# A change to a kernel

A Trainium2 kernel in raw Bass. Each change is traced through the code before it is run; then its result is given, and at the end why.

## The inputs

From the reference program:

~~~python
kernel_name = 'mk_hybrid_d2_jaxref_r8_0e72be'
~~~

The reference program's inputs, by name, type and shape:

~~~text
L0_attn_a_query: float32 [2, 1024, 256]
L0_attn_a_w_q: float32 [256, 2048]
L0_attn_a_b_q: float32 [2048]
L0_attn_a_w_k: float32 [256, 2048]
L0_attn_a_b_k: float32 [2048]
L0_attn_a_w_v: float32 [256, 2048]
L0_attn_a_b_v: float32 [2048]
L0_attn_a_w_o: float32 [2048, 256]
L0_attn_a_b_o: float32 [256]
L0_attn_b_Wk: float32 [256, 256]
L0_attn_b_Wv: float32 [256, 256]
L0_attn_b_Wo: float32 [256, 256]
L0_attn_b_ln_gamma: float32 [256]
L0_attn_b_ln_beta: float32 [256]
L0_ffn_w_gate_up: float32 [2048, 256]
L0_ffn_w_proj: float32 [256, 1024]
L1_attn_a_Wq: float32 [256, 256]
L1_attn_a_Wk: float32 [64, 256]
L1_attn_a_Wv: float32 [64, 256]
L1_attn_a_Wo: float32 [256, 256]
L1_attn_b_Wq: float32 [2048, 256]
L1_attn_b_Wk: float32 [2048, 256]
L1_attn_b_Wv: float32 [2048, 256]
L1_attn_b_Wo: float32 [256, 2048]
L1_ffn_SU_ug: float32 [256]
L1_ffn_SU_dp: float32 [1024]
L1_ffn_Wscale_ug: float32 [2048]
L1_ffn_Wscale_dp: float32 [256]
L1_ffn_W_up: float32 [1024, 256]
L1_ffn_W_gate: float32 [1024, 256]
L1_ffn_W_down: float32 [256, 1024]
~~~

## The kernel

This version passes the check below. Parts that the changes do not touch are left out, as marked.

~~~python
from contextlib import ExitStack
import concourse.bass as bass
from concourse import mybir
F32 = mybir.dt.float32
F32R = mybir.dt.float32r
BF16 = mybir.dt.bfloat16
ALU = mybir.AluOpType
ACT = mybir.ActivationFunctionType
AX = mybir.AxisListType
P = 128
BATCH, SEQ, D = 2, 1024, 256
TOK = BATCH * SEQ
NT = TOK // P
QT = SEQ // P
DC = D // P
LN_EPS = 1e-5
FLT_EPS = 2.0 ** -23
FF = 1024
FC = FF // P
HEADS = 16
DH = 128
BIG = 1e30
RAW = 12 * DH + 2 * D + 6
class Scope:
    def __init__(self, nc, name):
        self.nc, self.name, self.ctx, self.sems = nc, name, ExitStack(), []
    def __enter__(self):
        self.ctx.__enter__()
        return self
    def __exit__(self, *a):
        return self.ctx.__exit__(*a)
    def sb(self, name, shape, dt=F32):
        return self.ctx.enter_context(self.nc.sbuf_tensor(f"{self.name}_{name}", shape, dt))
    def ps(self, name, shape, dt=F32):
        return self.ctx.enter_context(self.nc.psum_tensor(f"{self.name}_{name}", shape, dt))
    def sem(self, name):
        self.sems.append(self.nc.alloc_semaphore(f"{self.name}_{name}"))
        return self.sems[-1]
    def clear(self):
        for sem in self.sems:
            self.nc.gpsimd.sem_clear(sem)
            self.nc.release_semaphore(sem)
    def block(self):
        self.ctx.callback(self.clear)
        return self.ctx.enter_context(self.nc.Block())
def layer_norm(nc, name, src, dst, consts, gamma_beta=None):
    split = isinstance(dst, list)
    with Scope(nc, name) as s:
# ... lines 49 to 58 left out
        low_done = s.sem("low")
        block = s.block()
        @block.vector
        def _(dve):
# ... lines 63 to 71 left out
            def normalise(g):
                if g >= 2:
                    dve.wait_ge(turn_done, g - 1)
                for j in range(GT):
                    t = g * GT + j
                    nc.vector.tensor_scalar(xn[g % 2][:, j, :], src[:, t, :], mv[:, t, 0:1], rstd[:, t:t + 1],
                                            ALU.subtract, ALU.mult).then_inc(xn_done, 1)
            normalise(0)
            for g in range(NG):
                if g < NG - 1:
                    normalise(g + 1)
                for c in range(DC if split else 0):
                    cols = slice(g * GT * P, (g + 1) * GT * P)
                    dve.wait_ge(copy_done, g * DC + (c + 1))
                    nc.vector.tensor_tensor(dst[1][:, c, cols], turned[g % 2][c][:, :],
                                            dst[0][:, c, cols].bitcast(F32), ALU.subtract).then_inc(low_done, 1)
        @block.scalar
        def _(act):
            act.wait_ge(mv_done, NT)
            nc.scalar.activation(std[:, :], mv[:, :, 1], ACT.Sqrt, bias=consts["eps"][:, 0:1]).then_inc(std_done, 1)
            for g in range(NG):
                act.wait_ge(turn_done, g + 1)
                for c in range(DC):
                    out = (dst[0] if split else dst)[:, c, g * GT * P:(g + 1) * GT * P]
                    if gamma_beta is None:
                        op = nc.scalar.activation(out, turned[g % 2][c][:, :], ACT.Copy)
                    else:
                        op = nc.scalar.activation(out, turned[g % 2][c][:, :], ACT.Identity,
                                                  scale=gamma_beta[:, c:c + 1],
                                                  bias=gamma_beta[:, DC + c:DC + c + 1])
                    op.then_inc(copy_done, 1)
        @block.tensor
        def _(pe):
            for g in range(NG):
                if g >= 2:
                    pe.wait_ge(low_done if split else copy_done, (g - 1) * DC)
                pe.wait_ge(xn_done, g * GT + GT)
                for c in range(DC):
                    for j in range(GT):
# ... lines 111 to 117 stand in the diff
    NPAIR = BATCH * HEADS // 2
    NHALF = BATCH * HEADS
# ... lines 120 to 122 left out
    with Scope(nc, name) as s:
        raw = s.sb("raw", [P, RAW])
# ... lines 125 to 145 left out
        if alibi:
            slope = [s.sb(f"slope{i}", [P, SEQ]) for i in range(2)]
# ... lines 148 to 153 stand in the diff
        slope_in = [s.sem(f"slope_in{i}") for i in range(2)]
        prep_done, wh_done, wl_done = s.sem("prep_done"), s.sem("wh_done"), s.sem("wl_done")
        full, high_done, low_done, o_out = s.sem("full"), s.sem("high_done"), s.sem("low_done"), s.sem("o_out")
# ... lines 157 to 160 left out
        block = s.block()
        def others(U):
# ... lines 163 to 174 left out
            elif n + 1 < NHALF:
                out += {1: [("q", n + 1, 0)], 3: [("k", n + 1, 0)], 4: [("q", n + 1, 1)],
                        5: [("k", n + 1, 1)]}.get(u, [])
                if m + 1 < NPAIR and n % PER_B < PER_B - 2:
# ... lines 179 to 184 stand in the diff
                out.append((kind, at, g))
            return out
# ... lines 187 to 191 left out
        for U in range(-1, LAST):
            order += turns(U) + others(U)
# ... lines 194 to 200 stand in the diff
            else:
                low_no[x] = len(low_no) + 1
        wsteps = [(m, x) for m in range(NPAIR)
                  for x in ["qk0", "v", "qk1", "o"] + (["bv"] if out_bias is not None and m < NPAIR // 2 else [])]
# ... lines 205 to 207 left out
        def bank(x):
            return A[pos[x] % 4]
        def ready(eng, x):
            if x[0] == "o":
                eng.wait_ge(o_out, out_no[x])
            else:
                eng.wait_ge(low_done, low_no[x])
        def at(U):
            return U % (2 * QT)
        QK = {e: slice(e * 4 * DH, (e + 1) * 4 * DH) for e in range(2)}
        WV = slice(8 * DH, 12 * DH)
        WO = slice(12 * DH, 12 * DH + 2 * D)
# ... lines 220 to 222 left out
        def _(sp):
            def load(m):
                if m > 0:
                    sp.wait_ge(wl_done, w_no[m - 1, "o"])
# ... lines 227 to 232 stand in the diff
                h = n % HEADS
                sp.dma_start(slope[n % 2][:, :], slopes[h:h + 1, :].broadcast_to([P, SEQ])
                             ).then_inc(slope_in[n % 2], 16)
            load(0)
            sp.dma_start(cap[:, :], cap_dram).then_inc(cap_in, 16)
            if out_bias is not None:
                sp.dma_start(bsum[:, :], out_bias).then_inc(cap_in, 16)
            if alibi:
                load_slope(0)
# ... lines 242 to 247 stand in the diff
        @block.gpsimd
        def _(pool):
            pool.wait_ge(cap_in, 32 if out_bias is not None else 16)
            def prescale(m):
                pool.wait_ge(raw_in, 16 * (m + 1))
                for e in range(2):
                    cols = raw[:, e * 4 * DH:e * 4 * DH + 2 * DH]
                    nc.gpsimd.tensor_scalar(cols, cols, SC, None, ALU.mult).then_inc(prep_done, 1)
                nc.gpsimd.tensor_scalar(bqk[m % 2][:, 0:2], raw[:, BQK:BQK + 2], SC, None,
                                        ALU.mult).then_inc(prep_done, 1)
                nc.gpsimd.tensor_copy(bqk[m % 2][:, 2:4], raw[:, BQK + 2:BQK + 4]).then_inc(prep_done, 1)
            def low(m, what):
                pool.wait_ge(wh_done, w_no[m, what])
                if what == "bv":
                    src = raw[:, BV:BV + 2].unsqueeze(2).broadcast_to([P, 2, P])
                    dst, hi = bvT[L][:, :, :], bvT[H][:, :, :]
                elif what == "v":
                    src, dst, hi = raw[:, WV], wv[L].rearrange("p c n -> p (c n)"), wv[H].rearrange("p c n -> p (c n)")
                elif what == "o":
                    src = raw[:, WO]
                    dst, hi = (wo[m % 2][x].rearrange("p e n -> p (e n)") for x in (L, H))
                else:
                    e = int(what[2])
                    src, dst, hi = raw[:, QK[e]], wqk[e][L][:, :], wqk[e][H][:, :]
                nc.gpsimd.tensor_tensor(dst, src, hi.bitcast(F32), ALU.subtract).then_inc(wl_done, 1)
            def inverse_std(b):
                pool.wait_ge(mv_done, (b + 1) * QT)
                nc.gpsimd.tensor_scalar(vare[:, :], mv[:, :, 1], LN_EPS, None, ALU.add).then_inc(vare_done, 1)
# ... lines 276 to 278 left out
            def take(x):
                if x[0] == "o":
# ... lines 281 to 286 left out
                    nc.gpsimd.tensor_tensor(X[:, t:t + 2, :], X[:, t:t + 2, :], part[(i - 1) % 2][:, :, :],
                                            ALU.add).then_inc(added, 1)
# ... lines 289 to 321 left out
        def _(pe):
# ... lines 323 to 348 left out
            def use(x):
                kind, n, i = x
# ... lines 351 to 368 left out
                elif kind == "v":
# ... lines 370 to 373 left out
                    for j in range(2):
                        t = 2 * i + j
                        for c in range(DC):
# ... lines 377 to 382 stand in the diff
                        mm = product(out[:, 0:D], [bvT[p][:, e, :] for p in (H, L)],
                                     [wo[n % 2][p][:, e, :] for p in (H, L)], start=(e == 0), stop=(e == 1))
                elif kind == "pv":
# ... lines 386 to 403 left out
            for U in range(-1, LAST):
                if 0 <= U < NU:
                    scores(U)
                for x in turns(U) + others(U):
                    if pos[x] >= 4:
                        ready(pe, order[pos[x] - 4])
                    (turn if x[0] == "t" else use)(x).then_inc(full, 1)
        @block.scalar
        def _(act):
            def split(m, what):
# ... lines 414 to 422 left out
                nc.scalar.activation(out, src, ACT.Copy).then_inc(wh_done, 1)
            def high(x):
                kind, n, i = x
                src = bank(x)[:, :]
                act.wait_ge(full, pos[x] + 1)
# ... lines 428 to 445 left out
                nc.scalar.activation(out, src, ACT.Copy).then_inc(high_done, 1)
            def scaled_out(x):
                _, n, g = x
                i = out_no[x]
                act.wait_ge(full, pos[x] + 1)
# ... lines 451 to 454 left out
                nc.scalar.activation(part[(i - 1) % 2][:, 0, :], bank(x)[:, 0:D], ACT.Copy, scale=rinv[:, c:c + 1])
                nc.scalar.activation(part[(i - 1) % 2][:, 1, :], bank(x)[:, D:2 * D], ACT.Copy,
                                     scale=rinv[:, c + 1:c + 2]).then_inc(o_out, 1)
            def exp(U):
                u = U % QT
                end = (u + 1) * P
                act.wait_ge(nmin_done, U + 1)
# ... lines 462 to 467 stand in the diff
            for U in range(0, LAST + 1):
# ... lines 469 to 475 stand in the diff
                for x in turns(U):
# ... lines 477 to 482 stand in the diff
                        split(m, "qk0")
# ... lines 484 to 491 left out
        def _(dve):
            def stat(b, j):
                nc.vector.bn_stats(stats[:, j, :], X[:, b * QT + j, :]).then_inc(stat_done, 1)
# ... lines 495 to 498 left out
            def normalise(b, j):
                dve.wait_ge(rstd_done, b + 1)
                nc.vector.tensor_scalar(xn[:, j, :], X[:, b * QT + j, :], mv[:, j, 0:1], rstd[:, j:j + 1],
                                        ALU.subtract, ALU.mult).then_inc(xn_done, 1)
            def low(x):
                kind, n, i = x
                src = bank(x)[:, :]
                if kind == "c":
                    dve.wait_ge(full, pos[x] + 1)
                    if n > 0:
# ... lines 509 to 514 stand in the diff
                    w = "qk".index(kind)
                    dst = (q, k)[w][n % 2]
                    cols = slice(i * 512, (i + 1) * 512)
                    nc.vector.scalar_tensor_tensor(dst[L][:, cols], src[:, :], bqk[m % 2][:, 2 * w + e:2 * w + e + 1],
                                                   dst[H][:, cols].bitcast(F32), ALU.add,
                                                   ALU.subtract).then_inc(low_done, 1)
                    return
                if kind == "x":
                    c, g = divmod(i, 2)
                    hi, lo = (XT[p][:, c, g * 512:(g + 1) * 512] for p in (H, L))
                elif kind == "v":
                    hi, lo = (V[n % 2][p][:, 2 * i:2 * i + 2, :].rearrange("p t n -> p (t n)") for p in (H, L))
                elif kind == "pv":
                    hi, lo, src = aT[i % 2][H][:, :], aT[i % 2][L][:, :], src[:, 0:2 * P]
                else:
                    u = n % QT
                    nb = min(4, u + 1 - 4 * i)
# ... lines 532 to 537 stand in the diff
                dve.wait_ge(score_done, U + 1)
                if alibi:
# ... lines 540 to 544 left out
                    src, add = prob[u % 4][:, 0:end], slope[n % 2][:, 0:end]
                else:
                    src, add = S[u % 2][:, 0:end], cap[:, SEQ - end:SEQ]
                nc.vector.tensor_tensor_reduce(out=src, in0=src, in1=add, scale=1.0, scalar=FAR, op0=ALU.add,
# ... lines 549 to 559 left out
            dve.wait_ge(cap_in, 32 if out_bias is not None else 16)
            for U in range(0, LAST + 1):
# ... lines 562 to 566 left out
                    smallest(U)
                for x in turns(U):
# ... lines 569 to 574 stand in the diff
                    if u == 0:
                        moments(1)
# ... lines 577 to 654 stand in the diff
    N = GT * P
    with Scope(nc, name) as s:
# ... lines 657 to 664 left out
        hT = [[s.sb(f"hT{i}{p}", [P, FC, N], F32R) for p in "hl"] for i in range(2)]
        gate = [s.ps(f"gate{i}", [P, N]) for i in range(2)]
        upp = [s.ps(f"up{i}", [P, N]) for i in range(2)]
        yp = [s.ps(f"y{i}", [P, 2 * D]) for i in range(2)]
        xp = [s.ps(f"xp{i}", [P, N]) for i in range(DC)]
        gu_done, y_done, xt_done = s.sem("gu_done"), s.sem("y_done"), s.sem("xt_done")
        sil_done, high_done, xh_done = s.sem("sil_done"), s.sem("high_done"), s.sem("xh_done")
        h_done, low_done, xl_done = s.sem("h_done"), s.sem("low_done"), s.sem("xl_done")
        stat_done, mv_done, xn_done, y_out = s.sem("stat"), s.sem("mv"), s.sem("xn"), s.sem("y_out")
        vare_done, rstd_done = s.sem("vare"), s.sem("rstd")
        if rms:
            sq = [s.sb(f"sq{i}", [P, N]) for i in range(2)]
            acc = [s.sb(f"acc{i}", [P, N]) for i in range(2)]
            msq = s.sb("msq", [P, GT])
            inv = s.sb("inv", [P, GT])
# ... lines 680 to 685 stand in the diff
            def product(out, terms, start, stop):
                for x, (lhs, rhs) in enumerate(terms):
                    mm = nc.tensor.matmul(out, lhs, rhs, start=start and x == 0, stop=stop and x == len(terms) - 1)
                return mm
            def gate_up(g, f):
                n = g * FC + f
# ... lines 692 to 704 left out
            def project(g, s):
# ... lines 706 to 709 left out
                for f in range(4 * half, 4 * half + 4):
                    if t == 0:
                        pe.wait_ge(low_done, FC * g + f + 1)
# ... lines 713 to 719 left out
            def turn(g, c):
# ... lines 721 to 725 left out
                for j in range(GT):
                    mm = nc.tensor.transpose(xp[c][:, j * P:(j + 1) * P], xn[:, j, c * P:(c + 1) * P],
                                             consts["ident"][:, :])
                mm.then_inc(xt_done, 1)
            def sums(g):
                pe.wait_ge(acc_done, FC * (g + 1))
                if g + 1 < NG:
                    pe.wait_ge(xl_done, DC * (g + 1) + 1)
                for j in range(GT):
                    mm = nc.tensor.matmul(ssp[:, j:j + 1], acc[g % 2][:, j * P:(j + 1) * P], consts["ones"][:, 0:1],
                                          start=(j == 0), stop=True, skip_group_check=True)
                mm.then_inc(ss_done, 1)
            turn(0, 0)
# ... lines 739 to 744 stand in the diff
                        gate_up(g, f)
                    if g >= 1:
                        project(g - 1, f)
                    if rms and g >= 1 and f == 2:
# ... lines 749 to 753 left out
        def _(act):
# ... lines 755 to 760 left out
            def high(g, f):
                n = g * FC + f
# ... lines 763 to 765 left out
                nc.scalar.activation(hT[g % 2][H][:, f, :], hf[f % 2][:, :], ACT.Copy).then_inc(high_done, 1)
                if rms:
                    if n >= 2:
                        act.wait_ge(acc_done, n - 1)
                    nc.scalar.activation(sq[f % 2][:, :], hf[f % 2][:, :], ACT.Square).then_inc(sq_done, 1)
# ... lines 771 to 776 stand in the diff
                for f in range(FC):
                    silu(g, f)
                    if g or f:
                        high(*divmod(g * FC + f - 1, FC))
                    if g + 1 < NG and f in (5, 6):
                        x_high(g + 1, f - 5)
            high(NG - 1, FC - 1)
        @block.gpsimd
        def _(pool):
            def inverse_std(g):
                pool.wait_ge(mv_done, GT * (g + 1))
                nc.gpsimd.tensor_scalar(vare[:, :], mv[:, :, 1], LN_EPS, None, ALU.add).then_inc(vare_done, 1)
# ... lines 789 to 791 left out
            def accumulate(g, f):
# ... lines 793 to 799 left out
                else:
                    pool.wait_ge(acc_done, n)
                    nc.gpsimd.tensor_tensor(a[:, :], a[:, :], sq[f % 2][:, :], ALU.add).then_inc(acc_done, 1)
            def inverse_rms(g):
                pool.wait_ge(msq_done, g + 1)
# ... lines 805 to 810 stand in the diff
                        accumulate(*divmod(g * FC + f - 1, FC))
                    if g + 1 < NG and f == 1:
                        inverse_std(g + 1)
                    if rms and g >= 1 and f == 3:
                        inverse_rms(g - 1)
        @block.vector
        def _(dve):
            def stat(g, j):
                nc.vector.bn_stats(stats[:, j, :], X[:, g * GT + j, :]).then_inc(stat_done, 1)
# ... lines 820 to 823 left out
            def normalise(g, tiles):
# ... lines 825 to 827 left out
                for j in tiles:
                    nc.vector.tensor_scalar(xn[:, j, :], X[:, g * GT + j, :], mv[:, j, 0:1], rstd[:, j:j + 1],
                                            ALU.subtract, ALU.mult).then_inc(xn_done, 1)
            def x_low(g, c):
                dve.wait_ge(xh_done, DC * g + c + 1)
                nc.vector.tensor_tensor(XT[g % 2][L][:, c, :], xp[c][:, :], XT[g % 2][H][:, c, :].bitcast(F32),
                                        ALU.subtract).then_inc(xl_done, 1)
            def multiply(g, f):
                n = g * FC + f
                dve.wait_ge(sil_done, n + 1)
                if n >= 2:
                    dve.wait_ge(low_done, n - 1)
                    if rms:
                        dve.wait_ge(sq_done, n - 1)
                nc.vector.tensor_tensor(hf[f % 2][:, :], sil[f % 2][:, :], upp[f % 2][:, :],
                                        ALU.mult).then_inc(h_done, 1)
            def low(g, f):
                dve.wait_ge(high_done, g * FC + f + 1)
                nc.vector.tensor_tensor(hT[g % 2][L][:, f, :], hf[f % 2][:, :], hT[g % 2][H][:, f, :].bitcast(F32),
                                        ALU.subtract).then_inc(low_done, 1)
            def mean_square(g):
                dve.wait_ge(ss_done, g + 1)
                nc.vector.tensor_scalar(msq[:, :], ssp[:, :], 1.0 / FF, FLT_EPS, ALU.mult,
                                        ALU.add).then_inc(msq_done, 1)
# ... lines 852 to 871 left out
            for g in range(NG + 1):
                for f in range(FC):
# ... lines 874 to 889 left out
                    add = scaled_add if rms else plain_add
# ... lines 891 to 895 left out
def hadamard_weights(nc, name, consts, io, w1, w2):
    with Scope(nc, name) as s:
        NCOL = 512
# ... lines 899 to 904 left out
        full = [s.sb(f"full{i}", [P, NCOL]) for i in range(2)]
        high_done, low_done, half_done = s.sem("high"), s.sem("low"), s.sem("half")
        acc = [s.ps(f"acc{i}", [P, NCOL]) for i in range(2)]
        w_in, dn_in, fold, mixed, done = (s.sem(x) for x in ("w_in", "dn_in", "fold", "mixed", "done"))
        block = s.block()
# ... lines 910 to 912 left out
        def _(sp):
            sp.dma_start(wdn[0][:, :, :], io["dn1"]).then_inc(dn_in, 16)
            sp.dma_start(wug[:, :, :], io["ug1"]).then_inc(w_in, 16)
            sp.dma_start(had[:, :, :], io["had"]).then_inc(w_in, 16)
            sp.dma_start(sc1[:, :], io["sc1"]).then_inc(w_in, 16)
            sp.dma_start(sc2[:, :], io["sc2"]).then_inc(w_in, 16)
            sp.dma_start(su[:, :], io["su"]).then_inc(w_in, 16)
# ... lines 920 to 974 left out
        def _(act):
            for k in range(n1 + n2):
                act.wait_ge(done, k + 1)
                nc.scalar.activation(place(w1[0], w2[0], k), full[k % 2][:, :], ACT.Copy).then_inc(high_done, 1)
        @block.gpsimd
        def _(pool):
            fold_chunks(pool)
            for k in range(n1 + n2):
                pool.wait_ge(high_done, k + 1)
                nc.gpsimd.tensor_tensor(place(w1[1], w2[1], k), full[k % 2][:, :],
                                        place(w1[0], w2[0], k).bitcast(F32), ALU.subtract).then_inc(low_done, 1)
def rotary_features(nc, name, XT, jobs, table):
    with Scope(nc, name) as s:
        N = 512
        cs = s.sb("cs", [P, 2, SEQ])
        w_sb = []
        for k, (dst, w_dram, M, tiles) in enumerate(jobs):
# ... lines 992 to 997 left out
        block = s.block()
        work = [(k, m, n) for k, job in enumerate(jobs) for m in range(job[3]) for n in range(TOK // N)]
        @block.sync
        def _(sp):
            sp.dma_start(cs[:, :, :], table).then_inc(w_in, 16)
            for k, job in enumerate(jobs):
                sp.dma_start(w_sb[k][:, :, :, :], job[1]).then_inc(w_in, 16)
        @block.tensor
        def _(pe):
            pe.wait_ge(w_in, 16 * (1 + len(jobs)))
            for i, (k, m, n) in enumerate(work):
                M = jobs[k][2]
                if i >= 2:
                    pe.wait_ge(mul_done, 2 * (i - 1))
                for v, bank in enumerate((pa, pb)):
                    for c in range(DC):
                        mm = nc.tensor.matmul(bank[i % 2][0:M, :], w_sb[k][:, v, c, m * M:(m + 1) * M],
                                              XT[:, c, n * N:(n + 1) * N], start=(c == 0), stop=(c == DC - 1))
                mm.then_inc(pe_done, 1)
        @block.vector
        def _(dve):
            dve.wait_ge(w_in, 16 * (1 + len(jobs)))
            for i, (k, m, n) in enumerate(work):
                M, pos = jobs[k][2], n * N % SEQ
                dve.wait_ge(pe_done, i + 1)
                if i >= 2:
                    dve.wait_ge(add_done, i - 1)
                nc.vector.tensor_tensor(ta[i % 2][0:M, :], pa[i % 2][0:M, :], cs[0:M, 0, pos:pos + N],
                                        ALU.mult).then_inc(mul_done, 1)
                nc.vector.tensor_tensor(tb[i % 2][0:M, :], pb[i % 2][0:M, :], cs[0:M, 1, pos:pos + N],
                                        ALU.mult).then_inc(mul_done, 1)
        @block.gpsimd
        def _(pool):
            for i, (k, m, n) in enumerate(work):
                dst, M = jobs[k][0], jobs[k][2]
                pool.wait_ge(mul_done, 2 * (i + 1))
                nc.gpsimd.tensor_tensor(dst[0:M, m, n * N:(n + 1) * N], ta[i % 2][0:M, :], tb[i % 2][0:M, :],
                                        ALU.add).then_inc(add_done, 1)
def project_tokens(nc, name, XT, w_dram, width, put):
    with Scope(nc, name) as s:
        w = s.sb("w", [P, DC, width])
        acc = [s.ps(f"acc{i}", [P, width]) for i in range(4)]
        w_in, pe_done, out_done = s.sem("w_in"), s.sem("pe"), s.sem("out")
        block = s.block()
        @block.sync
        def _(sp):
            sp.dma_start(w[:, :, :], w_dram).then_inc(w_in, 16)
        @block.tensor
        def _(pe):
            pe.wait_ge(w_in, 16)
            for t in range(NT):
                if t >= 4:
                    pe.wait_ge(out_done, t - 3)
                for c in range(DC):
                    mm = nc.tensor.matmul(acc[t % 4][:, :], XT[:, c, t * P:(t + 1) * P], w[:, c, :],
                                          start=(c == 0), stop=(c == DC - 1))
                mm.then_inc(pe_done, 1)
        @block.vector
        def _(dve):
            for t in range(NT):
                dve.wait_ge(pe_done, t + 1)
                put(t, acc[t % 4]).then_inc(out_done, 1)
def turn(nc, name, src, dst, consts, to_features):
    with Scope(nc, name) as s:
        bank = [s.ps(f"bank{i}", [P, 4 * P]) for i in range(4)]
        pe_done, out_done = s.sem("pe"), s.sem("out")
        block = s.block()
# ... lines 1065 to 1070 left out
        def _(pe):
            for i, (c, g) in enumerate(work):
                if i >= 4:
                    pe.wait_ge(out_done, i - 3)
                for j in range(4):
                    t = 4 * g + j
                    mm = nc.tensor.transpose(bank[i % 4][:, j * P:(j + 1) * P],
                                             tok(src, c, t) if to_features else feat(src, c, t), consts["ident"][:, :])
                mm.then_inc(pe_done, 1)
        @block.scalar
        def _(act):
            for i, (c, g) in enumerate(work):
                act.wait_ge(pe_done, i + 1)
                if to_features:
                    out = dst[:, c, g * 4 * P:(g + 1) * 4 * P]
                    nc.scalar.activation(out, bank[i % 4][:, :], ACT.Copy).then_inc(out_done, 1)
                else:
                    nc.scalar.activation(dst(c, g), bank[i % 4][:, :].rearrange("p (t n) -> p t n", n=P),
                                         ACT.Copy).then_inc(out_done, 1)
TERMS = [(0, 3), (1, 2), (2, 1)]
NROW = 48
def grouped_attention(nc, name, X, XT, consts, io):
# ... lines 1093 to 1097 left out
    with Scope(nc, name) as o:
        AO = o.sb("AO", [P, NT, D])
        Vx = o.sb("Vx", [P, NT, NKV, 32])
        with Scope(nc, name + "p") as p:
# ... lines 1102 to 1108 left out
                def _(pool):
                    nc.gpsimd.memset(Vx[:, :, :, HD:32], 0.0).then_inc(zd, 1)
                    pool.wait_ge(zd, 1)
                    nc.gpsimd.memset(Vx[:, :, :, HD:HD + 1], 1.0).then_inc(zd, 1)
# ... lines 1113 to 1115 left out
            with Scope(nc, name + "s") as s:
                N = 2048
                rem = [s.sb(f"rem{i}", [P, N]) for i in range(3)]
                part = [s.sb(f"part{i}", [P, 3, N], BF16) for i in range(3)]
                cast_done, rem_done, stored = s.sem("cast"), s.sem("rem"), s.sem("stored")
# ... lines 1121 to 1123 left out
                def _(act):
                    for k in range(3):
                        for i, (src, m, M) in enumerate(work):
                            if k:
                                act.wait_ge(rem_done, 3 * (k - 1) + i + 1)
                            x = rem[i][0:M, :] if k else src[0:M, m, :]
                            nc.scalar.activation(part[i][0:M, k, :], x, ACT.Copy).then_inc(cast_done, 1)
                @block.vector
                def _(dve):
                    for k in range(2):
                        for i, (src, m, M) in enumerate(work):
                            dve.wait_ge(cast_done, 3 * k + i + 1)
                            x = rem[i][0:M, :] if k else src[0:M, m, :]
                            nc.vector.tensor_tensor(rem[i][0:M, :], x, part[i][0:M, k, :],
                                                    ALU.subtract).then_inc(rem_done, 1)
                @block.sync
                def _(sp):
                    for k in range(3):
                        for i, (src, m, M) in enumerate(work):
                            sp.wait_ge(cast_done, 3 * k + i + 1)
                            if i == 2:
                                sp.dma_start(ks[k], part[i][0:M, k, :]).then_inc(stored, 16)
                                continue
                            for t in range(TOK // 512):
                                sp.dma_start(qs[k, 4 * m:4 * m + 4, :, t], part[i][:, k, t * 512:(t + 1) * 512]
                                             ).then_inc(stored, 16)
                    sp.wait_ge(stored, 16 * (3 + 3 * 2 * (TOK // 512)))
        with Scope(nc, name + "m") as s:
# ... lines 1152 to 1238 left out
            def _(sp):
                for h in range(NH):
                    n, _, _, qh = place(h)
                    for x in range(3):
                        sp.wait_ge(split_done, 5 * h + 2 * x + 1)
                        for g in range(2):
                            row = g * ROWS + NROW + x
                            sp.dma_start(Q[n % SLOTS][row:row + 1, qh, 2 * g:2 * g + 2, :]
                                         .rearrange("o s (t n) -> o (s t) n", n=P),
                                         mpart[8 * g:8 * g + 8, x, :]).then_inc(max_in, 16)
            @block.tensor
            def _(pe):
                def item(x):
                    kind, h, r = x
# ... lines 1253 to 1332 left out
            def _(dve):
                for x in items:
                    kind, h, r = x
# ... lines 1336 to 1397 left out
            def _(sp):
                sp.dma_start(masks[:, :], io["chunk"]).then_inc(m_in, 16)
                sp.dma_start(hm[:, :, :], io["hm"]).then_inc(m_in, 16)
# ... lines 1401 to 1430 left out
            def _(pool):
                def tile(t, slot):
                    pool.wait_ge(ab_done, t * NP + NP)
                    for j in range(NC):
                        for q in range(NCH):
                            pool.wait_ge(w_done, t * NS + (j * NCH + q + 1))
                            nc.gpsimd.tensor_tensor(WB[q][:, :], W[q][j % 2][:, :], AB[slot][q][:, j, 1, :],
                                                    ALU.add).then_inc(wb_done, 1)
                with pool.Fori(0, QT // 2) as i:
                    for slot in range(2):
                        tile(i * 2 + slot, slot)
# ... lines 1442 to 1517 left out
        block = s.block()
        @block.sync
        def _(sp):
            for dst, tile in zip(kept, tiles):
                sp.dma_start(dst, tile.rearrange("p c n -> p (c n)").bitcast(F32)).then_inc(kept_done, 16)
# ... lines 1523 to 1525 left out
        block = s.block()
        @block.sync
        def _(sp):
            sp.wait_ge(sem, value)
# ... lines 1530 to 1533 left out
        block = s.block()
        @block.sync
        def _(sp):
            for src, tile in zip(kept, tiles):
                sp.dma_start(tile.rearrange("p c n -> p (c n)").bitcast(F32), src).then_inc(back_in, 16)
    scope.ctx.callback(scope.clear)
    return back_in
def program(nc, io, out):
    with Scope(nc, "all") as s:
        X = s.sb("X", [P, NT, D])
# ... lines 1544 to 1546 left out
        group = s.sb("group", [P, P], BF16)
        gamma_beta = s.sb("gamma_beta", [P, 2 * DC])
        minus_half = s.sb("minus_half", [P, NT])
        consts = {"gamma_beta": gamma_beta, "ident": ident, "eps": eps, "ones": ones, "group": group,
                  "minus_half": minus_half}
        with Scope(nc, "load") as l:
# ... lines 1553 to 1555 left out
            def _(sp):
                sp.dma_start(X[:, :, :], io["x"]).then_inc(x_in, 16)
                sp.dma_start(ident[:, :], io["ident"]).then_inc(x_in, 16)
                sp.dma_start(group[:, :], io["group"]).then_inc(x_in, 16)
                sp.dma_start(gamma_beta[:, :], io["gamma_beta"]).then_inc(x_in, 16)
                sp.wait_ge(x_in, 64)
            @block.gpsimd
            def _(pool):
                nc.gpsimd.memset(eps[:, 0:1], LN_EPS).then_inc(made, 1)
                nc.gpsimd.memset(eps[:, 1:2], FLT_EPS).then_inc(made, 1)
                nc.gpsimd.memset(ones[:, :], 1.0).then_inc(made, 1)
# ... lines 1567 to 1579 stand in the diff
                delta_rule(nc, "dr3", X, XT, consts, io)
            ffn(nc, "ff4", X, consts, w1, w2, True)
        with Scope(nc, "s5") as o:
            XT = o.sb("XT", [P, DC, TOK])
            layer_norm(nc, "ln5", X, XT, consts)
            grouped_attention(nc, "ga5", X, XT, consts, io)
        kept = [nc.dram_tensor(f"kept{i}", (P, n), F32, kind="Internal").ap()
                for i, n in enumerate((DC * 2 * FF, DC * 2 * FF, FC * D, FC * D))]
        with Scope(nc, "hada") as t:
            w1 = parts(t, "w1", [P, DC, 2 * FF])
            w2 = parts(t, "w2", [P, FC, D])
# ... lines 1591 to 1595 left out
        with Scope(nc, "back") as t:
            w1 = parts(t, "w1", [P, DC, 2 * FF])
            w2 = parts(t, "w2", [P, FC, D])
            back_in = fetch_weights(nc, t, "fetch", kept, w1 + w2)
            ffn(nc, "ff8", X, consts, w1, w2, False, (back_in, 16 * 4))
        with Scope(nc, "save") as l:
# ... lines 1602 to 1604 left out
            def _(sp):
                sp.dma_start(out, X[:, :, :]).then_inc(saved, 16)
                sp.wait_ge(saved, 16)
def kernel(**inputs):
# ... lines 1609 to 1615 left out
    def chunks(w):
        return w.reshape(-1, P, w.shape[-1]).transpose(1, 0, 2)
    def pack(wq, wk, wv, wo, bq, bk, bv):
# ... lines 1619 to 1630 left out
    slopes = np.array([start * start ** i for i in range(HEADS)], f32)
# ... lines 1632 to 1649 left out
    def rope(width):
        inv = (1.0 / f32(10000.0) ** (np.arange(width // 2, dtype=f32) / f32(width // 2))).astype(f32)
        ang = np.arange(SEQ, dtype=f32)[None, :] * inv[np.arange(P) % (width // 2)][:, None]
        sign = np.where(np.arange(P) % width < width // 2, -1.0, 1.0).astype(f32)[:, None]
# ... lines 1654 to 1657 left out
    def rotary(w, width, order=slice(None)):
# ... lines 1659 to 1691 left out
    io = {k: nc.dram_tensor(f"in_{k}", v.shape, _mybir.dt.from_np(v.dtype), kind="ExternalInput").ap()
# ... lines 1693 to 1698 left out
~~~

## The check

Each version is built for the chip and then run in the instruction-level simulator with its race detector on. The run must end, and the outputs must be finite and agree with the reference within bounds. A version can fail by a data race, a semaphore race, a deadlock, NaN or inf, wrong values, a read of memory that it has not written, or a refusal by the build. The simulator fills memory that was never written with NaN and refuses most reads of bytes that still belong to an earlier tile.

## Change 1, to the kernel above

~~~diff
--- before.py
+++ after.py
@@ -111,7 +111,7 @@
                         mm = nc.tensor.transpose(turned[g % 2][c][:, j * P:(j + 1) * P],
                                                  xn[g % 2][:, j, c * P:(c + 1) * P], consts["ident"][:, :])
                 mm.then_inc(turn_done, 1)
-def causal_attention(nc, name, X, consts, pack, cap_dram, slopes=None, out_bias=None):
+def causal_attention(nc, name, X, consts, pack, cap_dram, slopes=None, out_bias=None, ternary=None):
     alibi = slopes is not None
     CLIP = 1024.0
     H, L = 0, 1
@@ -148,6 +148,14 @@
         if out_bias is not None:
             bsum = s.sb("bsum", [P, D])
             bvT = [s.sb(f"bvT{p}", [P, 2, P], F32R) for p in "hl"]
+        if ternary is not None:
+            t_src, t_out = ternary
+            NTERN = len(t_src)
+            traw = s.sb("traw", [P, 512])
+            twb, tmag, tsc, tup = (s.sb(f"t{x}", [P, 512], BF16) for x in ("wb", "mag", "sc", "up"))
+            tdn = tmag
+            traw_in, tcast_done, tmag_done = s.sem("traw_in"), s.sem("tcast_done"), s.sem("tmag_done")
+            tstep, tern_done = s.sem("tstep"), s.sem("tern_done")
         S = [s.ps(f"S{i}", [P, SEQ]) for i in range(2)]
         A = [s.ps(f"A{i}", [P, 4 * P]) for i in range(4)]
         raw_in, cap_in = s.sem("raw_in"), s.sem("cap_in")
@@ -179,6 +187,8 @@
                     out += {3: [("v", m + 1, 2 * (n % 2))], 7: [("v", m + 1, 2 * (n % 2) + 1)]}.get(u, [])
             if out_bias is not None and n < PER_B and n % 2 == 0 and u == 0:
                 out.append(("c", m, 0))
+            if ternary is not None and u == 7 and n < NTERN:
+                out.append(("w", n, 0))
             kind, g = ("pv", "o")[u % 2], (u - 4) // 2 % 4
             at = n if u >= 4 else n - 1
             if 0 <= at < NHALF:
@@ -194,7 +204,7 @@
         pos = {x: i for i, x in enumerate(order)}
         high_no, low_no, out_no = {}, {}, {}
         for x in order:
-            if x[0] not in ("c", "o"):
+            if x[0] not in ("c", "o", "w"):
                 high_no[x] = len(high_no) + 1
             if x[0] == "o":
                 out_no[x] = len(out_no) + 1
@@ -227,6 +237,12 @@
                     if (m - 1, "bv") in w_no:
                         sp.wait_ge(wl_done, w_no[m - 1, "bv"])
                 sp.dma_start(raw[:, :], pack[m % (HEADS // 2)]).then_inc(raw_in, 16)
+            def load_ternary(i):
+                if ternary is None or i >= NTERN:
+                    return
+                if i >= 1:
+                    sp.wait_ge(tcast_done, i)
+                sp.dma_start(traw[:, :], t_src[i]).then_inc(traw_in, 16)
             def load_slope(n):
                 if n >= 2:
                     sp.wait_ge(nmin_done, (n - 1) * QT)
@@ -242,6 +258,8 @@
                 load_slope(1)
             for m in range(1, NPAIR):
                 load(m)
+                load_ternary(2 * m - 2)
+                load_ternary(2 * m - 1)
                 if alibi:
                     load_slope(2 * m)
                     load_slope(2 * m + 1)
@@ -377,6 +395,9 @@
                             mm = product(out[:, j * 2 * DH:(j + 1) * 2 * DH],
                                          [XT[p][:, c, t * P:(t + 1) * P] for p in (H, L)],
                                          [wv[p][:, c, :] for p in (H, L)], start=(c == 0), stop=(c == DC - 1))
+                elif kind == "w":
+                    pe.wait_ge(tmag_done, n + 1)
+                    mm = nc.tensor.matmul(out[:, :], consts["group"][:, :], tmag[:, :], start=True, stop=True)
                 elif kind == "c":
                     pe.wait_ge(wl_done, w_no[n, "bv"])
                     for e in range(2):
@@ -462,6 +483,13 @@
                 src = prob[u % 4] if alibi else S[u % 2]
                 nc.scalar.activation(prob[u % 4][:, 0:end], src[:, 0:end], ACT.Exp, bias=nmin[:, at(U):at(U) + 1],
                                      scale=-1.0, accum_out=rsum[:, at(U):at(U) + 1]).then_inc(exp_done, 1)
+            def magnitude(i):
+                act.wait_ge(traw_in, 16 * (i + 1))
+                if i >= 1:
+                    act.wait_ge(tern_done, i)
+                nc.scalar.activation(twb[:, :], traw[:, :], ACT.Copy).then_inc(tcast_done, 1)
+                act.wait_ge(tcast_done, i + 1)
+                nc.scalar.activation(tmag[:, :], twb[:, :], ACT.Abs).then_inc(tmag_done, 1)
             act.wait_ge(prep_done, 4)
             for what in ("qk0", "v", "qk1", "o") + (("bv",) if out_bias is not None else ()):
                 split(0, what)
@@ -469,7 +497,7 @@
                 for x in others(U - 1):
                     if x[0] == "o":
                         scaled_out(x)
-                    elif x[0] != "c":
+                    elif x[0] not in ("c", "w"):
                         high(x)
                 if 1 <= U <= NU:
                     exp(U - 1)
@@ -477,6 +505,8 @@
                     high(x)
                 n, u = divmod(U, QT)
                 m = n // 2 + 1
+                if ternary is not None and u == 5 and n < NTERN:
+                    magnitude(n)
                 if m < NPAIR:
                     if n % 2 == 0 and u == 1:
                         act.wait_ge(prep_done, 4 * (m + 1))
@@ -509,6 +539,10 @@
                         dve.wait_ge(low_done, low_no["c", n - 1, 0])
                     nc.vector.tensor_tensor(bsum[:, :], src[:, 0:D], bsum[:, :], ALU.add).then_inc(low_done, 1)
                     return
+                if kind == "w":
+                    dve.wait_ge(full, pos[x] + 1)
+                    nc.vector.tensor_scalar(tsc[:, :], src[:, :], 1e-8, None, ALU.max).then_inc(low_done, 1)
+                    return
                 dve.wait_ge(high_done, high_no[x])
                 if kind in "qk":
                     m, e = divmod(n, 2)
@@ -532,6 +566,23 @@
                     hi, lo = (pT[u // 2 % 2][p][:, 4 * i:4 * i + nb, u % 2 * P:(u % 2 + 1) * P] for p in (H, L))
                     src = src[:, 0:nb * P].rearrange("p (k n) -> p k n", n=P)
                 nc.vector.tensor_tensor(lo, src, hi.bitcast(F32), ALU.subtract).then_inc(low_done, 1)
+            def ternary_step(i, step):
+                if step == 0:
+                    dve.wait_ge(low_done, low_no["w", i, 0])
+                    nc.vector.scalar_tensor_tensor(tup[:, :], tsc[:, :], 257.0 / 512.0, twb[:, :],
+                                                   ALU.mult, ALU.is_lt).then_inc(tstep, 1)
+                    nc.vector.scalar_tensor_tensor(tdn[:, :], tsc[:, :], -257.0 / 512.0, twb[:, :],
+                                                   ALU.mult, ALU.is_gt).then_inc(tstep, 1)
+                    return
+                dve.wait_ge(tstep, 5 * i + 1 + step)
+                if step == 1:
+                    nc.vector.tensor_tensor(tup[:, :], tup[:, :], tdn[:, :], ALU.subtract).then_inc(tstep, 1)
+                elif step == 2:
+                    nc.vector.tensor_tensor(tdn[:, :], tup[:, :], tsc[:, :], ALU.mult).then_inc(tstep, 1)
+                elif step == 3:
+                    nc.vector.tensor_tensor(tup[:, :], tdn[:, :], twb[:, :], ALU.subtract).then_inc(tstep, 1)
+                else:
+                    nc.vector.tensor_tensor(t_out[i], twb[:, :], tup[:, :], ALU.add).then_inc(tern_done, 1)
             def smallest(U):
                 n, u = divmod(U, QT)
                 end = (u + 1) * P
@@ -569,6 +620,10 @@
                     low(x)
                 if u % 2 == 0 and U >= 4 and U - 4 < NU:
                     inverse(*divmod((U - 4) // 2, 4))
+                if ternary is not None and 1 <= n <= NTERN and u < 4:
+                    ternary_step(n - 1, u)
+                    if u == 3:
+                        ternary_step(n - 1, 4)
                 if n == PER_B - 3:
                     stat(1, u)
                 if n == PER_B - 2:
@@ -577,78 +632,7 @@
                     if 3 <= u < 7:
                         normalise(1, 2 * (u - 3))
                         normalise(1, 2 * (u - 3) + 1)
-def ternary_weights(nc, name, consts, w_dram, dst, chunks, width):
-    with Scope(nc, name) as s:
-        NCOL = 512
-        n = chunks * width // NCOL
-        raw = s.sb("raw", [P, chunks * width])
-        wb = s.sb("wb", [P, chunks * width], BF16)
-        mag = s.sb("mag", [P, 2, NCOL], BF16)
-        sc = s.sb("sc", [P, 2, NCOL], BF16)
-        up = s.sb("up", [P, NCOL], BF16)
-        dn = s.sb("dn", [P, NCOL], BF16)
-        sign = s.sb("sign", [P, NCOL], BF16)
-        q = s.sb("q", [P, NCOL], BF16)
-        dlt = s.sb("dlt", [P, NCOL], BF16)
-        out = [s.sb(f"out{i}", [P, NCOL], BF16) for i in range(2)]
-        mean = [s.ps(f"mean{i}", [P, NCOL]) for i in range(2)]
-        raw_in, cast_done, mag_done, mean_done, step = (s.sem(x) for x in ("raw", "cast", "mag", "mean", "step"))
-        sc_done, out_done, put_done = s.sem("sc"), s.sem("out"), s.sem("put")
-        block = s.block()
-        dflat = dst.rearrange("p c n -> p (c n)")
-        @block.sync
-        def _(sp):
-            sp.dma_start(raw[:, :], w_dram).then_inc(raw_in, 16)
-        @block.scalar
-        def _(act):
-            def put(i):
-                act.wait_ge(out_done, i + 1)
-                nc.scalar.activation(dflat[:, i * NCOL:(i + 1) * NCOL], out[i % 2][:, :],
-                                     ACT.Copy).then_inc(put_done, 1)
-            act.wait_ge(raw_in, 16)
-            for i in range(n):
-                c = slice(i * NCOL, (i + 1) * NCOL)
-                nc.scalar.activation(wb[:, c], raw[:, c], ACT.Copy).then_inc(cast_done, 1)
-                act.wait_ge(cast_done, i + 1)
-                if i >= 2:
-                    act.wait_ge(mean_done, i - 1)
-                nc.scalar.activation(mag[:, i % 2, :], wb[:, c], ACT.Abs).then_inc(mag_done, 1)
-                if i >= 1:
-                    put(i - 1)
-            put(n - 1)
-        @block.tensor
-        def _(pe):
-            for i in range(n):
-                pe.wait_ge(mag_done, i + 1)
-                if i >= 2:
-                    pe.wait_ge(sc_done, i - 1)
-                nc.tensor.matmul(mean[i % 2][:, :], consts["group"][:, :], mag[:, i % 2, :],
-                                 start=True, stop=True).then_inc(mean_done, 1)
-        @block.vector
-        def _(dve):
-            k = [0]
-            def then(op):
-                k[0] += 1
-                op.then_inc(step, 1)
-                dve.wait_ge(step, k[0])
-            for i in range(n):
-                c = slice(i * NCOL, (i + 1) * NCOL)
-                dve.wait_ge(mean_done, i + 1)
-                nc.vector.tensor_scalar(sc[:, i % 2, :], mean[i % 2][:, :], 1e-8, None, ALU.max).then_inc(sc_done, 1)
-                dve.wait_ge(sc_done, i + 1)
-                nc.vector.scalar_tensor_tensor(up[:, :], sc[:, i % 2, :], 257.0 / 512.0, wb[:, c],
-                                               ALU.mult, ALU.is_lt).then_inc(step, 1)
-                nc.vector.scalar_tensor_tensor(dn[:, :], sc[:, i % 2, :], -257.0 / 512.0, wb[:, c],
-                                               ALU.mult, ALU.is_gt).then_inc(step, 1)
-                k[0] += 2
-                dve.wait_ge(step, k[0])
-                then(nc.vector.tensor_tensor(sign[:, :], up[:, :], dn[:, :], ALU.subtract))
-                then(nc.vector.tensor_tensor(q[:, :], sign[:, :], sc[:, i % 2, :], ALU.mult))
-                then(nc.vector.tensor_tensor(dlt[:, :], q[:, :], wb[:, c], ALU.subtract))
-                if i >= 2:
-                    dve.wait_ge(put_done, i - 1)
-                nc.vector.tensor_tensor(out[i % 2][:, :], wb[:, c], dlt[:, :], ALU.add).then_inc(out_done, 1)
-def ffn(nc, name, X, consts, w1, w2, rms, weights_in=None):
+def ffn(nc, name, X, consts, w1, w2, rms, weights_in=None, convert=None):
     H, L = 0, 1
     GT = 4
     NG = NT // GT
@@ -680,6 +664,9 @@
             ssp = xp[0][:, 0:GT]
             sq_done, acc_done, ss_done = s.sem("sq_done"), s.sem("acc_done"), s.sem("ss_done")
             msq_done, inv_done = s.sem("msq"), s.sem("inv")
+        if convert is not None:
+            POOL_PART = 3
+            act_conv, pool_conv = s.sem("act_conv"), s.sem("pool_conv")
         block = s.block()
         @block.tensor
         def _(pe):
@@ -739,6 +726,9 @@
             turn(0, 1)
             if weights_in is not None:
                 pe.wait_ge(*weights_in)
+            if convert is not None:
+                pe.wait_ge(act_conv, len(convert) - POOL_PART)
+                pe.wait_ge(pool_conv, POOL_PART)
             for g in range(NG + 1):
                 for f in range(FC):
                     if g < NG:
@@ -771,6 +761,9 @@
             def x_high(g, c):
                 act.wait_ge(xt_done, DC * g + c + 1)
                 nc.scalar.activation(XT[g % 2][H][:, c, :], xp[c][:, :], ACT.Copy).then_inc(xh_done, 1)
+            if convert is not None:
+                for dst, src in convert[POOL_PART:]:
+                    nc.scalar.activation(dst, src, ACT.Copy).then_inc(act_conv, 1)
             x_high(0, 0)
             x_high(0, 1)
             for g in range(NG):
@@ -805,6 +798,9 @@
                 nc.gpsimd.tensor_tensor(inv[:, :], msq[:, :], consts["minus_half"][:, 0:GT],
                                         ALU.pow).then_inc(inv_done, 1)
             inverse_std(0)
+            if convert is not None:
+                for dst, src in convert[:POOL_PART]:
+                    nc.gpsimd.tensor_copy(dst, src).then_inc(pool_conv, 1)
             for g in range(NG + 1):
                 for f in range(FC):
                     if rms and (g or f) and g * FC + f <= NG * FC:
@@ -1567,13 +1563,16 @@
                 nc.gpsimd.memset(minus_half[:, :], -0.5).then_inc(made, 1)
         def parts(scope, name, shape):
             return [scope.sb(name + p, shape, F32R) for p in "hl"]
-        causal_attention(nc, "at1", X, consts, io["pack0"], io["cap0"], out_bias=io["bo"])
         with Scope(nc, "tern") as t:
+            tern = t.sb("q", [P, 12, 512], BF16)
+            causal_attention(nc, "at1", X, consts, io["pack0"], io["cap0"], out_bias=io["bo"],
+                             ternary=([io[w][:, c:c + 512] for w, n in (("gu0", DC * 2 * FF), ("pr0", FC * D))
+                                       for c in range(0, n, 512)], [tern[:, i, :] for i in range(12)]))
             w1 = [t.sb("w1", [P, DC, 2 * FF], F32R)]
             w2 = [t.sb("w2", [P, FC, D], F32R)]
-            ternary_weights(nc, "tq1", consts, io["gu0"], w1[0], DC, 2 * FF)
-            ternary_weights(nc, "tq2", consts, io["pr0"], w2[0], FC, D)
-            ffn(nc, "ff2", X, consts, w1, w2, True)
+            flat = [w[0].rearrange("p c n -> p (c n)") for w in (w1, w2)]
+            ffn(nc, "ff2", X, consts, w1, w2, True,
+                convert=[(flat[i // 8][:, i % 8 * 512:(i % 8 + 1) * 512], tern[:, i, :]) for i in range(12)])
             with Scope(nc, "s3") as o:
                 XT = o.sb("XT", [P, DC, TOK])
                 layer_norm(nc, "ln3", X, XT, consts)
~~~

### Trace

1. Hunks in order.
- `causal_attention` gains `ternary`. It allocates `traw` [P,512] F32, four BF16 tiles `twb, tmag, tsc, tup` (with `tdn = tmag`), and five semaphores.
- `others` emits `("w", n, 0)` at u == 7; `high_no` skips it.
- SP gains `load_ternary`; PE gains a matmul on `tmag` into a bank of `A`; ACT gains `magnitude`.
- DVE gains a "w" arm in `low`, and `ternary_step`.
- `ternary_weights` is removed.
- `ffn` gains `convert`: nine copies on ACT, three on Pool, with two semaphores.
- `program` allocates `tern` [P,12,512] BF16 before at1 and passes slices.

2. Indices. `gu0` is 2·1024 = 2048 wide per chunk, times DC = 2, so 4096 columns and 8 pieces. `pr0` is 8·256 = 2048 columns and 4 pieces. NTERN = 12. `flat[i // 8][:, i % 8 * 512:...]` sends i = 0..7 to w1 columns 0..4095 and i = 8..11 to w2 columns 0..2047. Both destinations are fully covered.

3. Could the SP queue deadlock? `load_ternary(0)` follows `load(1)`, which needs only the pair 0 splits made before the loop. `load_ternary(1)` needs `tcast_done` 1, from `magnitude(0)` at U=5. `load(2)` comes next, and its raw data is wanted at n=2, u=1 (U=17). Middle trip m=4: `load_ternary(6)` needs `tcast_done` 6, from `magnitude(5)` at U=45; `load_ternary(7)` needs 7, from `magnitude(6)` at U=53; `load(5)` is wanted at n=8, u=1 (U=65). At m=6 the last real load is 11, needing `tcast_done` 11 at U=85, and it feeds `magnitude(11)` at U=93. Each wait points to an earlier U, so no cycle shows in the printed lines.

4. `traw` reuse: `sp.wait_ge(tcast_done, i)` means the cast that read load i-1 has finished, and that cast waited `16 * i`. Only one DMA is ever outstanding on `traw_in`, so 16·(i+1) is exact. Closed.

5. Does `magnitude(i)` overwrite `twb` or `tmag` too early? It waits `tern_done` i. That comes from `ternary_step(i-1, 4)` at n = i, u = 3, two turns before u = 5. Step 4 is the last reader of `twb` and `tup`, and step 3, the last reader of `tdn`, was waited through `tstep`. The Abs reads `twb` after `act.wait_ge(tcast_done, i + 1)`, which meets the Trainium skill's warning that program order alone does not make a same-engine read-after-write safe on the vector engine.

6. `tdn = tmag`: can DVE overwrite `tmag` while PE streams it? Step 0 waits `low_done` at `low_no["w", i, 0]`. That `low` waited `full` at `pos[x] + 1`, incremented by the matmul itself, so the moving read is finished. Closed.

7. `tstep` arithmetic. Step 0 adds 2 and steps 1, 2 and 3 add 1 each, so 5 per piece. The wait is `5 * i + 1 + step`: step 1 needs 5i+2, step 2 needs 5i+3, step 3 needs 5i+4, step 4 needs 5i+5. For i=0 these are 2, 3, 4, 5; for i=11 they are 57 to 60. Each equals everything issued earlier. The in-place write `tup - tdn` has identical source and destination patterns. Piece i+1's `tsc` and `tup` writes are ordered through `tern_done`, `tmag_done` and `full`.

8. Bank handling. "w" takes `A[pos % 4]`, 512 fp32, one 2 KiB bank. Its successor four places on calls `ready`, which waits `low_done, low_no[x]`, because the numbering excludes only "o". DVE's arm increments `low_done` once. ACT skips "w" in the others loop through `x[0] not in ("c", "w")`, so `high_done` numbering stays aligned. DVE's loop over `others(U - 1)` lies in omitted lines; the added "w" arm in `low` is consistent with it, and "c" already travels that path. Piece 0 is emitted at U=7, reduced at U=8, and step 0 runs later in that same U=8 trip.

9. Does PE wait at U=8n+7 on something ACT cannot reach? `tmag_done` n+1 comes from ACT at U=8n+5, and ACT needs there only PE work from turns up to 8n+5. The last piece: "w" 11 at U=95, steps at U=96..99, well inside 32 heads. No hang.

10. U = -1 gives n = -1, u = 7, and `n < NTERN` is true. Would `("w", -1, 0)` be emitted? Then `pe.wait_ge(tmag_done, 0)` would pass and the matmul would read an unwritten `tmag`. The treatment of U < 0 in `others` stands in omitted lines, so whether control reaches the new append there is not shown. This stays a real exposure, unresolved.

11. Operands. `group` and `tmag` are both BF16. `tsc` comes from one PSUM input into SBUF. Pool's `tensor_copy` goes SBUF to SBUF, so it touches no PSUM. `scalar_tensor_tensor` keeps the forms the removed block used, with the same constants, and the values pass through the same BF16 roundings. F32R weights are exact images of BF16.

12. `ffn`: PE waits `act_conv` 12 − 3 = 9 and `pool_conv` 3 before the first `gate_up`. ACT issues its nine copies before `x_high(0, 0)` and Pool its three after `inverse_std(0)`; neither waits on PE work behind the new PE waits. `tern` was written in at1, whose block has ended. ff4 reuses w1 and w2 without `convert`, already filled.

13. Space. at1 grows by 12 KiB of `tern` and 6 KiB of work tiles. The attention tiles (q, k, V, pT, prob, XT, X, weights and the others) are perhaps already near 190 KiB, but the allocations stand in omitted lines, `xn` among them, so no total can be formed against roughly 208 KiB. `tern` also stays live through delta_rule and ff4, adding 12 KiB there. A refusal for space is possible, not shown.

14. Weighing. No printed line yields a race, a hang or a wrong value. The riskiest new access is DVE's write of `tdn` over `tmag`, closed by `dve.wait_ge(low_done, low_no["w", i, 0])`. The residual doubts are the SBUF total, then the U = -1 item. The forecast is a pass, with a space refusal the leading alternative.

Verdict before the run: it passes the check (chance of passing: 68 in 100).

### Result

The version passed the check. It also gave the right result on a Trainium2 chip.

## Why change 1 passed

A near version deadlocked:

~~~text
DeadlockException: Deadlock detected!
simulate(): machine quiescent with 47 timeline(s) still parked — deadlock:
  core 0 I-12310: parked on SemWait { wait: SyncWait { sync_type: semaphore, id: 115, ant_name: Some("at1_high_done"), wait_mode: sem_ge_imm, wait_value: Some(13), wait_reg: None }, receive_overhead_ns: 7 }
  core 0 I-168: parked on SemWait { wait: SyncWait { sync_type: semaphore, id: 107, ant_name: Some("at1_raw_in"), wait_mode: sem_ge_imm, wait_value: Some(32), wait_reg: None }, receive_overhead_ns: 35 }
[cut]
~~~

From that version to this one:

~~~diff
--- before.py
+++ after.py
@@ -257,10 +257,8 @@
                 load_slope(0)
                 load_slope(1)
-            load_ternary(0)
-            load_ternary(1)
             for m in range(1, NPAIR):
                 load(m)
-                load_ternary(2 * m)
-                load_ternary(2 * m + 1)
+                load_ternary(2 * m - 2)
+                load_ternary(2 * m - 1)
                 if alibi:
                     load_slope(2 * m)
~~~

The easiest place to break is the order of the SP queue. `load_ternary(i)` blocks on `sp.wait_ge(tcast_done, i)`, and only `magnitude(i - 1)`, at U = 8(i-1)+5, raises that count. A `load(m)` queued behind it waits too, yet ACT needs pair m at n = 2(m-1), u = 1, that is U = 16m-15, where it stands on `act.wait_ge(prep_done, 4 * (m + 1))`. By program order from the code, whatever precedes `load(m)` must be released before that turn.

Here `load(m)` precedes `load_ternary(2 * m - 2)` and `load_ternary(2 * m - 1)`. The last ternary load before `load(m)` is piece 2m-3, released by `magnitude(2m-4)` at U = 16m-27, twelve turns early; before `load(1)` there is none.

The near version put `load_ternary(1)` ahead of `load(1)`. It needs `magnitude(0)` at U=5, but ACT stops at U=1 for `prep_done` 8, which needs `prescale(1)`, which needs `raw_in` 32 from `load(1)`. The message prints exactly that wait, `at1_raw_in` at 32, likely Pool's in `prescale(1)`; the park on `at1_high_done` 13 is likely DVE behind the stalled ACT. The engines are not named. Removing the two loads ahead of the loop and lowering the loop's piece indices by two, so that each pair of ternary loads moves one `load(m)` later, is the whole difference.

The trace in hindsight. Step 3 decided it: it set each cast's turn against the turn that wants the next raw load, and the recount agrees (U=5 before 17, U=53 before 65, U=85 before `magnitude(11)` at U=93). Step 14 ranked the `tdn` write as riskiest; that write is ordered, but the near run shows the SP order was the narrower place. Step 10 rested on left-out lines: the pass settles that no `("w", -1, 0)` read an unwritten `tmag`. Step 13's "near 190 KiB" was a guess, and the pass settles that both scopes fit. Part of step 8, DVE's loop over `others(U - 1)`, also rested on left-out lines.

To carry over. When a throttled load joins an in-order DMA queue, compare the turn that releases its wait with the turn at which the consumer needs the next load queued behind it, the first trip included.
